# A change to a kernel

A Trainium2 kernel in Tile. Each change is traced through the code before it is run; then its result is given, and at the end why.

## The reference

~~~python
import numpy as np
import jax
import jax.numpy as jnp
def _softmax(x, axis=-1):
    return jax.nn.softmax(x, axis=axis)
def _gelu(x):
    return jax.nn.gelu(x, approximate=True)
def _silu(x):
    return jax.nn.silu(x)
def _sigmoid(x):
    return jax.nn.sigmoid(x)
def _layernorm(x, axis=-1, eps=1e-05):
    m = jnp.mean(x, axis=axis, keepdims=True)
    v = jnp.var(x, axis=axis, keepdims=True)
    return (x - m) / jnp.sqrt(v + eps)
def _scatter_add(tgt, idx, src, axis=0):
    return tgt.at[idx].add(src)
def _segment_sum(src, seg, n):
    return jax.ops.segment_sum(src, seg, n)
kernel_name = 'mk_macaron_d1_jaxref_r4_5a853a'
def setup_inputs(seed: int=0):
    np.random.seed(seed)
    _w = jnp.asarray
    def _L0_attn_setup():
        import jax, jax.numpy as jnp
        import numpy as np
        B, S, D, H = (2, 512, 256, 16)
        HD = D // H
        key = jax.random.key(seed)
        ks = jax.random.split(key, 5)
        return {'x': jax.random.normal(ks[0], (B, S, D), dtype=jnp.float32), 'qkv_w': jax.random.normal(ks[1], (3 * D, D), dtype=jnp.float32) * (1.0 / np.sqrt(D)), 'qkv_b': jax.random.normal(ks[2], (3 * D,), dtype=jnp.float32) * 0.02, 'proj_w': jax.random.normal(ks[3], (D, D), dtype=jnp.float32) * (1.0 / np.sqrt(D)), 'proj_b': jax.random.normal(ks[4], (D,), dtype=jnp.float32) * 0.02}
    _L0_attn_in = _L0_attn_setup()
    def _L0_ffn_setup():
        import jax, jax.numpy as jnp
        import numpy as np
        TOP_K = 4
        CAP_FACTOR = 4
        def swiglu(x, w1, w2, w3):
            return jax.nn.silu(x @ w1) * (x @ w3) @ w2
        key = jax.random.key(seed)
        ks = jax.random.split(key, 8)
        B, S, D, H, E = (2, 512, 256, 128, 32)
        Hs = 2 * H
        sd = lambda *sh: 1.0 / np.sqrt(sh[-2])
        x = jax.random.normal(ks[0], (B, S, D), dtype=jnp.float32)
        Wg = jax.random.normal(ks[1], (D, E), dtype=jnp.float32) * (1.0 / np.sqrt(D))
        W1 = jax.random.normal(ks[2], (E, D, H), dtype=jnp.float32) * (1.0 / np.sqrt(D))
        W3 = jax.random.normal(ks[3], (E, D, H), dtype=jnp.float32) * (1.0 / np.sqrt(D))
        W2 = jax.random.normal(ks[4], (E, H, D), dtype=jnp.float32) * (1.0 / np.sqrt(H))
        Ws1 = jax.random.normal(ks[5], (D, Hs), dtype=jnp.float32) * (1.0 / np.sqrt(D))
        Ws3 = jax.random.normal(ks[6], (D, Hs), dtype=jnp.float32) * (1.0 / np.sqrt(D))
        Ws2 = jax.random.normal(ks[7], (Hs, D), dtype=jnp.float32) * (1.0 / np.sqrt(Hs))
        return {'x': x, 'Wg': Wg, 'W1': W1, 'W2': W2, 'W3': W3, 'Ws1': Ws1, 'Ws2': Ws2, 'Ws3': Ws3}
    _L0_ffn_in = _L0_ffn_setup()
    _d = {'L0_attn_x': _L0_attn_in['x'], 'L0_attn_qkv_w': _L0_attn_in['qkv_w'], 'L0_attn_qkv_b': _L0_attn_in['qkv_b'], 'L0_attn_proj_w': _L0_attn_in['proj_w'], 'L0_attn_proj_b': _L0_attn_in['proj_b'], 'L0_ffn_Wg': _L0_ffn_in['Wg'], 'L0_ffn_W1': _L0_ffn_in['W1'], 'L0_ffn_W2': _L0_ffn_in['W2'], 'L0_ffn_W3': _L0_ffn_in['W3'], 'L0_ffn_Ws1': _L0_ffn_in['Ws1'], 'L0_ffn_Ws2': _L0_ffn_in['Ws2'], 'L0_ffn_Ws3': _L0_ffn_in['Ws3']}
    _x0 = _d['L0_attn_x']
    _d['L0_attn_x'] = jax.random.normal(jax.random.fold_in(jax.random.key(seed), 1), (1, 4096, 256), dtype=_x0.dtype)
    del _x0
    return _d
def reference(L0_attn_x, L0_attn_qkv_w, L0_attn_qkv_b, L0_attn_proj_w, L0_attn_proj_b, L0_ffn_Wg, L0_ffn_W1, L0_ffn_W2, L0_ffn_W3, L0_ffn_Ws1, L0_ffn_Ws2, L0_ffn_Ws3):
    def _L0_attn_ref(x, qkv_w, qkv_b, proj_w, proj_b):
        import jax, jax.numpy as jnp
        import numpy as np
        B, S, D, H = (2, 512, 256, 16)
        HD = D // H
        b, s, d = x.shape
        qkv = jnp.einsum('bsd,ed->bse', x, qkv_w) + qkv_b
        qkv = qkv.reshape(b, s, 3, H, HD)
        q = jnp.transpose(qkv[:, :, 0], (0, 2, 1, 3))
        k = jnp.transpose(qkv[:, :, 1], (0, 2, 1, 3))
        v = jnp.transpose(qkv[:, :, 2], (0, 2, 1, 3))
        scale = 1.0 / jnp.sqrt(jnp.asarray(HD, dtype=x.dtype))
        scores = jnp.einsum('bhqe,bhke->bhqk', q, k) * scale
        attn = jax.nn.softmax(scores, axis=-1)
        out = jnp.einsum('bhqk,bhke->bhqe', attn, v)
        out = jnp.transpose(out, (0, 2, 1, 3)).reshape(b, s, d)
        out = jnp.einsum('bsd,ed->bse', out, proj_w) + proj_b
        return out
    def _L0_ffn_ref(x, Wg, W1, W2, W3, Ws1, Ws2, Ws3):
        import jax, jax.numpy as jnp
        import numpy as np
        TOP_K = 4
        CAP_FACTOR = 4
        def swiglu(x, w1, w2, w3):
            return jax.nn.silu(x @ w1) * (x @ w3) @ w2
        B, S, D = x.shape
        E = Wg.shape[1]
        T = B * S
        xf = x.reshape(T, D)
        scores = jax.nn.softmax(xf @ Wg, axis=-1)
        weights, indices = jax.lax.top_k(scores, TOP_K)
        P = T * TOP_K
        pair_expert = indices.reshape(-1)
        pair_token = jnp.repeat(jnp.arange(T), TOP_K)
        pair_weight = weights.reshape(-1).astype(xf.dtype)
        C = CAP_FACTOR * P // E
        y = jnp.zeros_like(xf)
        for e in range(E):
            pos = jnp.nonzero(pair_expert == e, size=C, fill_value=P)[0]
            valid = pos < P
            safe = jnp.minimum(pos, P - 1)
            tok = jnp.where(valid, pair_token[safe], 0)
            w = jnp.where(valid, pair_weight[safe], 0.0)
            xg = xf[tok]
            out = swiglu(xg, W1[e], W2[e], W3[e]) * w[:, None]
            y = y.at[tok].add(out)
        z = swiglu(xf, Ws1, Ws2, Ws3)
        return (y + z).reshape(B, S, D)
    x = L0_attn_x
    x = x + 0.5 * _L0_ffn_ref(_layernorm(x, axis=-1), L0_ffn_Wg, L0_ffn_W1, L0_ffn_W2, L0_ffn_W3, L0_ffn_Ws1, L0_ffn_Ws2, L0_ffn_Ws3)
    x = x + _L0_attn_ref(_layernorm(x, axis=-1), L0_attn_qkv_w, L0_attn_qkv_b, L0_attn_proj_w, L0_attn_proj_b)
    x = x + 0.5 * _L0_ffn_ref(_layernorm(x, axis=-1), L0_ffn_Wg, L0_ffn_W1, L0_ffn_W2, L0_ffn_W3, L0_ffn_Ws1, L0_ffn_Ws2, L0_ffn_Ws3)
    return x
_drawn_inputs = setup_inputs
def setup_inputs(seed=0):
    import zlib
    import numpy as np
    out = dict(_drawn_inputs(seed))
    spreads = {}
    factors = {'L0_attn_proj_b': 3.162}
    for name, (base, spread) in spreads.items():
        noise = np.random.default_rng([zlib.crc32(name.encode()), seed]).standard_normal(out[name].shape)
        drawn = base * np.exp(spread * noise) if base else spread * noise
        out[name] = jnp.asarray(drawn.astype(out[name].dtype))
    for name, factor in factors.items():
        out[name] = (out[name] * factor).astype(out[name].dtype)
    return out
~~~

## The kernel

This version passes the check below. Parts that the changes do not touch are left out, as marked.

~~~python
from contextlib import ExitStack
import concourse.bass as bass
import concourse.tile as tile
from concourse import mybir
from concourse._compat import with_exitstack
from concourse.bass_isa import ReduceOp
from concourse.masks import make_identity, make_upper_triangular
F32 = mybir.dt.float32
I32 = mybir.dt.int32
U32 = mybir.dt.uint32
AF = mybir.ActivationFunctionType
ALU = mybir.AluOpType
AX = mybir.AxisListType
PSUM = bass.MemoryType.PSUM
DRAM = bass.MemoryType.DRAM
P = 128
T = 4096
D = 256
NT = T // P
NC = D // P
EPS = 1e-5
NH = 16
HD = 16
HP = 32
NG = NH * HP // P
HG = NH // NG
HV = HD + 1
QB = 512
QT = QB // P
NQB = T // QB
SCALE = 0.25
SAFE = 60.0
E = 32
K = 4
H = 128
# ... lines 36 to 42 stand in the diff
NSLOT = E * S0 + NOVMAX * BO
CLEARED = E * S0 + NOV * BO
LATER = (3, 4, 5, 6)
PIECES = 24
RW = D + 2 * K
KR = K + 1
BIG = float(1 << 20)
ORDERED = {getattr(mybir.EngineType, n) for n in ("PE", "Activation", "DVE", "SP")}
@with_exitstack
def kernel_body(
    ctx: ExitStack,
# ... lines 54 to 56 left out
    bqk: bass.AP,
    bv: bass.AP,
    wproj: bass.AP,
# ... lines 60 to 62 left out
    ws13: bass.AP,
    ws2: bass.AP,
    out: bass.AP,
):
    nc = tc.nc
    const = ctx.enter_context(tc.tile_pool(name="const", bufs=1))
    dram = ctx.enter_context(tc.tile_pool(name="dram", bufs=1, space=DRAM))
    x_in = x.rearrange("b (t p) d -> p (b t) d", p=P)
    x_out = out.rearrange("b (t p) d -> p (b t) d", p=P)
    xgs = [dram.tile([NSLOT + P, RW], F32, name=f"xg{i}") for i in range(2)]
    ys = dram.tile([NSLOT + T * KR, D], F32, name="ys")
    by_token = ys[NSLOT:, :].rearrange("(t p k) d -> p t k d", p=P, k=KR)
    x1 = dram.tile([T, D], F32, name="x1")
    x1_at = x1[:].rearrange("(t p) d -> p t d", p=P)
    xTd = dram.tile([len(LATER), P, NC * QB], F32, name="xTd")
    qd = dram.tile([NQB, NG // 2, 2 * HG, HV, QB], F32, name="qd")
    ident = const.tile([P, P], F32, name="ident")
    make_identity(nc, ident[:])
    before = const.tile([P, P], F32, name="before")
    make_upper_triangular(nc, before[:], val=1.0, diag=False)
    ones = const.tile([P, P], F32, name="ones")
    nc.gpsimd.memset(ones[:], 1.0)
    def iota(name, shape, pattern, base, step):
        t = const.tile(shape, F32, name=name)
        nc.gpsimd.iota(
            t[:], pattern, base=base, channel_multiplier=step, allow_small_or_imprecise_dtypes=True
        )
        return t
    iota_e = iota("iota_e", [P, E], [[1, E]], 0, 0)
    iota_b = iota("iota_b", [P, NOVMAX], [[1, NOVMAX]], 0, 0)
    iota_p = iota("iota_p", [P, 1], [[0, 1]], 0, 1)
# ... lines 94 to 118 stand in the diff
            st = pool.tile([P, 6], F32, tag="st", name="st")
            nc.vector.bn_stats(st[:], xt[:, i, :])
            nc.vector.bn_aggr(mv[:, i, :], st[:])
        ve = pool.tile([P, n], F32, tag="ve", name="ve")
        nc.vector.tensor_scalar(ve[:], mv[:, :, 1], EPS, None, ALU.add)
        r = pool.tile([P, n], F32, tag="r", name="r")
        r2 = pool.tile([P, n], F32, tag="r2", name="r2")
        nc.vector.tensor_scalar(
            r2[:].bitcast(I32), ve[:].bitcast(I32), 1, None, ALU.arith_shift_right
        )
        nc.vector.tensor_scalar(
            r[:].bitcast(I32), r2[:].bitcast(I32), -1.0, float(0x5F3759DF), ALU.mult, ALU.add
        )
        for _ in range(3):
            nc.vector.scalar_tensor_tensor(r2[:], r[:], -0.5, r[:], ALU.mult, ALU.mult)
            nc.vector.tensor_mul(r2[:], r2[:], ve[:])
            nc.vector.scalar_tensor_tensor(r[:], r2[:], 1.5, r[:], ALU.add, ALU.mult)
        yield
        if on_act:
            nc.vector.scalar_tensor_tensor(r2[:], mv[:, :, 0], -1.0, r[:], ALU.mult, ALU.mult)
        for i in range(n):
            if on_act:
                nc.scalar.activation(
                    xn[i], xt[:, i, :], AF.Identity, bias=r2[:, i : i + 1], scale=r[:, i : i + 1]
                )
            else:
                nc.vector.tensor_scalar(
                    xn[i], xt[:, i, :], mv[:, i, 0:1], r[:, i : i + 1], ALU.subtract, ALU.mult
                )
    def turned(pm, xn, n, xT, copy):
        for c in range(NC):
            for i0 in range(0, n, QT):
                tp = pm.tile([P, QB], F32, tag="m", name="tp")
                for i in range(QT):
                    nc.tensor.transpose(
                        tp[:, i * P : (i + 1) * P], xn[i0 + i][:, c * P : (c + 1) * P], ident[:]
                    )
# ... lines 156 to 165 stand in the diff
                t = keep.tile([P, m], F32, name=f"{name}{index}")
# ... lines 167 to 185 stand in the diff
            yield
            yield from turned(pm, rows, n, xT, self.copy)
            lg = pm.tile([P, n, E], F32, tag="m", name="lg")
            for t in range(n):
                for c in range(NC):
                    nc.tensor.matmul(
                        lg[:, t, :],
                        xT[:, c, t * P : (t + 1) * P],
                        wg_sb[:, c, :],
                        start=(c == 0),
                        stop=(c == NC - 1),
                    )
            red = tile([P, n], "red")
            sc = tile(shape, "sc")
            nc.vector.tensor_reduce(red[:], lg[:], AX.X, ALU.max)
# ... lines 201 to 204 left out
            nc.vector.tensor_reduce(den[:], sc[:], AX.X, ALU.add)
            nc.vector.reciprocal(den[:], den[:])
            nc.vector.tensor_tensor(sc[:], sc[:], over_e(den[:]), ALU.mult)
# ... lines 208 to 212 left out
            nc.vector.tensor_scalar(
                xr[:, :, D + K :], iota_y[:, :n, :], float(t0 * P * KR), None, ALU.add
            )
            idxf = xr[:, :, D : D + K]
            nc.vector.tensor_copy(idxf, idx[:, :, 0:K])
            yield
            hot = [tile(shape, f"hot{k}") for k in range(K)]
            mask = tile(shape, "mask")
            for k in range(K):
                nc.vector.tensor_tensor(
                    hot[k][:], over_t(iota_e[:]), over_e(idxf[:, :, k]), ALU.is_equal
# ... lines 224 to 238 left out
            nc.vector.tensor_copy(cum[:, 0, :], count[:])
# ... lines 240 to 253 left out
            begin, number, had = (self.given[:, i, ch, :] for i in range(3))
# ... lines 255 to 257 left out
            nc.vector.tensor_tensor_scan(end[:], ones[:, 0:E], number, total[:], ALU.mult, ALU.add)
# ... lines 259 to 262 left out
            nc.vector.tensor_scalar(
                anew[:], anew[:], float(BO), float(E * S0 - S0), ALU.mult, ALU.add
            )
            nc.vector.tensor_sub(anew[:], anew[:], shift[:])
            full = tile([P, E], "full")
            nc.vector.tensor_scalar(full[:], held[:], float(BO), float(S0), ALU.mult, ALU.add)
            behind = tile([P, E], "behind")
            nc.vector.tensor_sub(behind[:], shift[:], first[:])
            over = tile(shape, "over")
            nc.vector.tensor_scalar(over[:], pos[:], float(CAP), BIG, ALU.is_ge, ALU.mult)
            nc.vector.tensor_tensor(over[:], over[:], over_t(first[:]), ALU.add)
            step = tile(shape, "step")
            nc.vector.scalar_tensor_tensor(
                step[:], pos[:], float(S0), over_t(behind[:]), ALU.is_ge, ALU.mult
# ... lines 277 to 279 left out
            nc.vector.tensor_tensor(step[:], step[:], over_t(anew[:]), ALU.mult)
# ... lines 281 to 284 left out
            nc.vector.tensor_add(shift[:], shift[:], full[:])
            nc.vector.tensor_copy(held[:], need[:])
            yield
            slot = tile([P, n, K], "slot")
            for k in range(K):
                nc.vector.tensor_mul(hot[k][:], hot[k][:], pos[:])
                nc.vector.tensor_reduce(slot[:, :, k], hot[k][:], AX.X, ALU.add)
            beyond = tile([P, n, K], "beyond")
            nc.vector.tensor_scalar(beyond[:], slot[:], BIG, -BIG, ALU.is_ge, ALU.mult)
            nc.vector.tensor_add(self.sidx[:, chunk, :], slot[:], beyond[:])
            nc.vector.tensor_scalar(beyond[:], slot[:], BIG, 0.5, ALU.is_lt, ALU.mult)
            nc.vector.tensor_mul(self.wk[:, chunk, :], top[:, :, 0:K], beyond[:])
            group = f"scatter{self.index}"
            for t in range(n):
                for k in range(K):
                    ins = nc.gpsimd.indirect_dma_start(
                        out=self.xg[:],
                        out_offset=bass.IndirectOffsetOnAxis(
                            ap=self.sidx[:, t0 + t, k : k + 1], axis=0
                        ),
                        in_=xr[:, t, :],
                        in_offset=None,
                    ).ins
                    tc.declare_no_dep(ins, group=group, reason="rows of their own")
                    tc.add_to_no_dep_group(group, ins)
# ... lines 310 to 316 stand in the diff
                    for j in range(2):
                        ps = pm.tile([P, QB], F32, tag="m", name="sh_ps")
                        h0 = j * HS + hc * P
                        for c in range(NC):
                            nc.tensor.matmul(
                                ps[:],
                                ws13_sb[:, c, h0 : h0 + P],
                                xT[:, c, i0 * P : (i0 + QT) * P],
                                start=(c == 0),
                                stop=(c == NC - 1),
                            )
                        if j == 0:
                            th = pool.tile([P, QB], F32, tag="th", name="th")
                            nc.scalar.activation(th[:], ps[:], AF.Tanh, scale=0.5)
                            nc.vector.scalar_tensor_tensor(
                                u[:], th[:], 1.0, ps[:], ALU.add, ALU.mult
# ... lines 333 to 336 left out
                for i in range(0, QT, 2):
                    o = pm.tile([P, 2, D], F32, tag="m", name="so")
                    for j in range(2):
                        for hc in range(nh):
                            nc.tensor.matmul(
                                o[:, j, :],
                                hT[:, hc, (i + j) * P : (i + j + 1) * P],
                                ws2_sb[:, hc, :],
                                start=(hc == 0),
                                stop=(hc == nh - 1),
                            )
                    t = i0 + i
                    nc.vector.scalar_tensor_tensor(
# ... lines 350 to 357 stand in the diff
            for hc in range(nh):
                pair = []
                for j in range(2):
                    ps = pm.tile([P, QB], F32, tag="m", name="sh_ps")
                    h0 = j * HS + hc * P
                    for c in range(NC):
                        nc.tensor.matmul(
                            ps[:],
                            ws13_sb[:, c, h0 : h0 + P],
                            xT[:, c, :],
                            start=(c == 0),
                            stop=(c == NC - 1),
                        )
                    pair.append(ps)
                th = pool.tile([P, QB], F32, tag="th", name="th", bufs=2 * bufs - 2)
# ... lines 373 to 375 left out
            hT = pool.tile([P, nh, QB], F32, tag="shT", name="shT", bufs=bufs)
            for hc, (th, h1, h3) in enumerate(made):
                u = pool.tile([P, QB], F32, tag="u", name="u")
                nc.vector.scalar_tensor_tensor(u[:], th[:], 1.0, h1[:], ALU.add, ALU.mult)
                nc.vector.tensor_mul(hT[:, hc, :], u[:], h3[:])
            yield
            for i in range(0, QT, 2):
                o = pm.tile([P, 2, D], F32, tag="m", name="so")
                for j in range(2):
                    for hc in range(nh):
                        nc.tensor.matmul(
                            o[:, j, :],
                            hT[:, hc, (i + j) * P : (i + j + 1) * P],
                            ws2_sb[:, hc, :],
                            start=(hc == 0),
                            stop=(hc == nh - 1),
                        )
                part = xt[:, i : i + 2, :]
                nc.vector.scalar_tensor_tensor(part, o[:], 0.25, part, ALU.mult, ALU.add)
            nc.sync.dma_start(by_token[:, t0 : t0 + QT, K, :], xt)
            yield
        def low(self, pool):
            least = pool.tile([P, 1], F32, name="least", bufs=1)
            nc.vector.tensor_reduce(least[:], self.count[:], AX.X, ALU.min)
            flag = pool.tile([P, 1], I32, name="low", bufs=1)
# ... lines 401 to 407 stand in the diff
                at[:],
                [[0, E], [P, n]],
                base=0,
                channel_multiplier=1,
                allow_small_or_imprecise_dtypes=True,
            )
            row = pool.tile(shape, F32, name="low_row", bufs=1)
            nc.gpsimd.iota(
                row[:],
                [[S0, E], [P, n]],
# ... lines 418 to 421 left out
            count = self.count[:].unsqueeze(2).to_broadcast(shape)
            nc.vector.tensor_tensor(at[:], at[:], count, ALU.is_lt)
            nc.vector.tensor_scalar(at[:], at[:], float(NSLOT), None, ALU.mult)
            nc.vector.tensor_add(row[:], row[:], at[:])
            away = pool.tile([P, 1], F32, name="low_away", bufs=1)
            nc.vector.tensor_scalar(away[:], iota_p[:], float(NSLOT), None, ALU.add)
# ... lines 428 to 431 left out
            for i in range(E * n):
                nc.gpsimd.indirect_dma_start(
                    out=self.xg[:],
# ... lines 435 to 438 left out
        def experts(self, low=None):
            if low is not None:
                few = nc.values_load(low[0:1, 0:1], min_val=0, max_val=1)
                with tc.If(few > 0), tc.tile_pool(name="low", bufs=1) as pool:
                    self.clear_low(pool)
            with (
                tc.tile_pool(name=f"expert{self.index}", bufs=3, reuse_waits="tile") as pool,
                tc.tile_pool(name=f"ps_t{self.index}", bufs=2, space=PSUM) as ps_t,
                tc.tile_pool(name=f"ps_h{self.index}", bufs=4, space=PSUM) as ps_h,
                tc.tile_pool(name=f"ps_o{self.index}", bufs=2, space=PSUM) as ps_o,
            ):
                ps = (ps_t, ps_h, ps_o)
                with tc.manual_schedule(engines=ORDERED):
                    blocks = []
                    for e in range(E):
                        blocks.append(("expert", e))
                        blocks += [
                            ("more", b) for b in range(e * NOV // E, (e + 1) * NOV // E)
                        ]
                    self.run_blocks(blocks, pool, ps)
                    large = nc.values_load(self.more[0:1, 0:1], min_val=0, max_val=1)
                    with tc.If(large > 0):
                        self.clear_rest(pool, ps_t, self.halves)
                        self.run_blocks([("more", b) for b in range(NOV, NOVMAX)], pool, ps)
        def share_out(self, pool, pm, scratch):
            def tile(n, name, dtype=F32, pool=pool):
                name = f"{name}_{self.index}"
                return pool.tile([P, n], dtype, tag=name, name=name, bufs=1)
# ... lines 467 to 481 left out
            nch = P // E
# ... lines 483 to 511 left out
        def clear_rest(self, pool, ps_t, halves):
            nch = P // E
# ... lines 514 to 552 left out
        def run_blocks(self, blocks, pool, ps):
# ... lines 554 to 557 left out
            def rows(i):
# ... lines 559 to 587 left out
        def load_rows(self, kind, i, pool):
# ... lines 589 to 595 left out
            rows = self.xg[r : r + n * P, :].rearrange("(p i) d -> p i d", p=P)
# ... lines 597 to 600 left out
        def turn(self, b, pool, ps_t):
            n, xb = b["n"], b["xb"]
            xT = pool.tile([P, NC, S0], F32, tag="xT", name="xT", bufs=2)
# ... lines 604 to 624 left out
            b["xT"], b["toi"] = xT, toi
        def first_half(self, b, pool, ps_h):
            w, xT, n = b["w"], b["xT"], b["n"]
            h = []
            for j in range(2):
                ps = ps_h.tile([P, S0], F32, tag="h", name="h")
                for c in range(NC):
                    nc.tensor.matmul(
                        ps[:, : n * P],
                        w[:, (j * NC + c) * H : (j * NC + c + 1) * H],
                        xT[:, c, : n * P],
                        start=(c == 0),
                        stop=(c == NC - 1),
                    )
                h.append(ps)
            s1 = pool.tile([P, S0], F32, tag="s1", name="s1", bufs=2)
            nc.scalar.activation(s1[:, : n * P], h[0][:, : n * P], AF.Silu)
            hT = pool.tile([P, S0], F32, tag="hT", name="hT", bufs=2)
            nc.vector.tensor_mul(hT[:, : n * P], s1[:, : n * P], h[1][:, : n * P])
            b["hT"] = hT
        def second_half(self, b, pool, ps_o):
            w2, hT, n = b["w"][:, 2 * NC * H :], b["hT"], b["n"]
            yb = pool.tile([P, S0 // P, D], F32, tag="yb", name="yb", bufs=6)
            group = f"send{self.index}"
            for i0 in range(0, n, 2):
                m = min(2, n - i0)
                o = ps_o.tile([P, 2, D], F32, tag="o", name="o")
                for i in range(m):
                    nc.tensor.matmul(
                        o[:, i, :], hT[:, (i0 + i) * P : (i0 + i + 1) * P], w2, start=True, stop=True
                    )
                if i0 % 4:
                    nc.scalar.copy(yb[:, i0 : i0 + m, :], o[:, :m, :])
                else:
                    nc.vector.tensor_copy(yb[:, i0 : i0 + m, :], o[:, :m, :])
            for i in range(n):
# ... lines 661 to 666 left out
                tc.declare_no_dep(ins, group=group, reason="rows of their own")
                tc.add_to_no_dep_group(group, ins)
        def finished(self, pool, t, xt):
            y = pool.tile([P, KR, D], F32, tag="y", name="y")
            nc.sync.dma_start(y[:], by_token[:, t, :, :])
            self.add_up(y, t, xt)
        def add_up(self, y, t, xt):
            for k in range(K):
                nc.vector.scalar_tensor_tensor(
                    xt,
                    y[:, k, :],
                    self.wk[:, t, k : k + 1],
                    y[:, K, :] if k == 0 else xt,
                    ALU.mult,
# ... lines 681 to 687 stand in the diff
            tc.manual_schedule(engines=ORDERED),
        ):
# ... lines 690 to 732 stand in the diff
                        h * QT,
                        pool,
                        pm,
                    )
            half = halves()
            late = []
            def finish():
# ... lines 740 to 754 stand in the diff
                next(two, None)
                if ch + 2 < nch:
# ... lines 757 to 764 stand in the diff
                next(it)
                next(it)
                finish()
                late.append(it)
            finish()
        return flag
    def projections(layer, side):
        keep, kT, v = side
        norm = keep.tile([P, 2, NQB], F32, name="norm")
        sums = keep.tile([P, NC, NQB], F32, name="sums")
        with (
            tc.tile_pool(name="proj", bufs=2, reuse_waits="tile") as pool,
            tc.tile_pool(name="ps_p", bufs=8, space=PSUM) as pm,
            tc.manual_schedule(engines=ORDERED),
        ):
            wqk_sb = pool.tile([P, NC, 2, NG // 2, P], F32, name="wqk_sb", bufs=1)
            for cc in range(NC):
                for a in range(2):
                    for g in range(NG):
                        h, i = divmod(g, 2)
                        first_col = (a * NG + g) * P
                        nc.scalar.dma_start(
                            wqk_sb[:, cc, a, h].rearrange("p (j i d) -> p i j d", j=HG, i=2)[:, i],
                            wqkv[
                                cc * P : (cc + 1) * P, first_col : first_col + P
                            ].rearrange("p (j r) -> p j r", j=HG)[:, :, :HD],
# ... lines 791 to 793 left out
            nc.vector.stream_shuffle(
                swapped[:], bqk_sb[:], [(r + HD) % HP for r in range(HP)]
            )
            by_half = "p (a h i) -> p a h i"
            first_bias = bqk_sb[:].rearrange(by_half, a=2, i=2)[:, :, :, 0]
            second_bias = swapped[:].rearrange(by_half, a=2, i=2)[:, :, :, 1]
            high_half = pool.tile([P, 1], F32, name="high_half", bufs=1)
            nc.vector.tensor_scalar(high_half[:], low_half[:], -1.0, 1.0, ALU.mult, ALU.add)
            nc.vector.tensor_scalar(bias_sb[:], first_bias, low_half[:], None, ALU.mult)
            nc.vector.scalar_tensor_tensor(
                bias_sb[:], second_bias, high_half[:], bias_sb[:], ALU.mult, ALU.add
            )
            one_row = pool.tile([P, 1], F32, name="one_row", bufs=1)
            nc.vector.tensor_scalar(one_row[:], behind[:], SCALE, None, ALU.mult)
            wv_sb = pool.tile([P, NC, NH, HD], F32, name="wv_sb", bufs=1)
            for c in range(NC):
                nc.scalar.dma_start(
                    wv_sb[:, c],
                    wqkv[c * P : (c + 1) * P, 2 * NG * P :].rearrange(
                        "p (h r) -> p h r", r=HP
                    )[:, :, :HD],
                )
            bv_sb = pool.tile([1, NH, HD], F32, name="bv_sb", bufs=1)
            nc.scalar.dma_start(bv_sb[:], bv.rearrange("o (h r) -> o h r", r=HP)[:, :, :HD])
            bproj_sb = pool.tile([P, D], F32, name="bproj_sb", bufs=1)
            nc.scalar.dma_start(bproj_sb[:], bproj.to_broadcast([P, D]))
            nc.vector.memset(v[:, :, :, HD : HD + 1], 1.0)
# ... lines 821 to 825 left out
            def begin(c):
                xt = pool.tile([P, QT, D], F32, tag="x", name="xt")
# ... lines 828 to 832 left out
                rows = [xn[:, i, :] for i in range(QT)]
# ... lines 834 to 887 left out
            def values(c, xT):
                for t in range(0, QT, 2):
# ... lines 890 to 906 left out
                    t0 = c * QT + t
# ... lines 908 to 913 left out
            rows = begin(0)
            for c in range(NQB):
                xT = pool.tile([P, NC, QB], F32, tag="xT", name="xT")
# ... lines 917 to 928 left out
                if c + 1 < NQB:
                    rows = begin(c + 1)
# ... lines 931 to 970 left out
            shift = small.tile([P, 1], F32, name="shift")
            nc.vector.tensor_scalar(shift[:], top[:, 0:1], -1.0, SAFE, ALU.mult, ALU.add)
            nc.vector.tensor_scalar(shift[:], shift[:], 0.0, -4 * SAFE, ALU.min, ALU.max)
            low = small.tile([P, 1], F32, name="low")
# ... lines 975 to 977 left out
            flag = small.tile([P, 1], I32, name="flag")
# ... lines 979 to 985 left out
    def take_maxima(kT):
        with (
            tc.tile_pool(name="maxima", bufs=2, reuse_waits="tile") as pool,
            tc.tile_pool(name="ps_x", bufs=3, space=PSUM) as ps_x,
        ):
            for b in range(NQB):
                for g in range(NG):
                    q = pool.tile([P, QB], F32, tag="q", name="q")
                    nc.vector.memset(q[:], 0.0)
                    read_queries(q, b, g)
                    most = pool.tile([P, QB], F32, tag="most", name="most")
                    for t in range(QT):
                        neg = pool.tile([P, P], F32, tag="neg", name="neg")
                        nc.gpsimd.memset(neg[:], 0.0)
                        for j in range(HG):
                            rows = slice(j * HP, (j + 1) * HP)
                            part = pool.tile([P, NQB // 2], F32, tag="part", name="part")
                            for i in range(NQB // 2):
                                ps = ps_x.tile([P, 2, QB], F32, tag="s", name="max_ps")
                                for a in range(2):
                                    k0 = (2 * i + a) * QB
                                    nc.tensor.matmul(
                                        ps[:, a, :],
                                        q[rows, t * P : (t + 1) * P],
                                        kT[rows, g, k0 : k0 + QB],
                                        start=True,
                                        stop=True,
                                    )
                                nc.vector.tensor_reduce(
                                    part[:, i : i + 1], ps[:], AX.XY, ALU.max
                                )
                            col = j * HP + HD
                            nc.vector.tensor_reduce(
                                neg[:, col : col + 1], part[:], AX.X, ALU.max, negate=True
                            )
                        tp = ps_x.tile([P, P], F32, tag="m", name="neg_ps", bufs=1)
                        nc.tensor.transpose(tp[:], neg[:], ident[:])
                        cols = slice(t * P, (t + 1) * P)
                        nc.vector.tensor_copy(most[:, cols], tp[:])
                    for j in range(HG):
                        r = j * HP + HD
                        nc.sync.dma_start(
                            qd[b, g // 2, 2 * j + g % 2, HD : HD + 1, :], most[r : r + 1, :]
                        )
    class Banks:
        RING = 6
        def __init__(self, pool):
            self.all = pool.tile([P, self.RING + 2, QB], F32, name="banks")
            self.next = 0
            self.turn = 0
            self.over = False
            self.lent = 0
# ... lines 1038 to 1041 left out
        def tile(self, shape, dtype, tag, name):
            self.lent = 1
            if self.over:
                self.next = (self.next + 1) % (self.RING + 2)
            bank = self.all[:, self.next if self.over else self.other(), :]
            n = 1
            for m in shape[1:]:
                n *= m
            names = "abcd"[: len(shape) - 1]
            sizes = dict(zip(names, shape[1:]))
            return bank[:, :n].rearrange(f"p ({' '.join(names)}) -> p {' '.join(names)}", **sizes)
# ... lines 1053 to 1069 left out
    def attention(layer, kT, v, shift, keep):
        steps = [(b, g, t) for b in range(NQB) for g in range(NG) for t in range(NT)]
        later = {}
        qs, xs, outs = {}, {}, {}
        with (
            tc.tile_pool(name="attend", bufs=2, reuse_waits="tile") as pool,
            tc.tile_pool(name="ps_a", bufs=1, space=PSUM) as ps_a,
            tc.manual_schedule(engines=ORDERED),
        ):
# ... lines 1079 to 1093 left out
            def scores(b, g, t):
                banks, runs = pm.scores()
                q = qs[b, g]
                for j in range(HG):
                    rows = slice(j * HP, (j + 1) * HP)
# ... lines 1099 to 1159 left out
            def front(b):
# ... lines 1161 to 1165 left out
                def both():
                    xt = xs[b]
# ... lines 1168 to 1200 left out
            for n, (b, g, t) in enumerate(steps):
                if t == 0 and n + NT < len(steps):
                    nb, ng, _ = steps[n + NT]
# ... lines 1204 to 1220 left out
            def half(b, xt, xT):
# ... lines 1222 to 1231 left out
            def go_on(b, pieces=1):
                for _ in range(pieces):
                    next(halves[b])
# ... lines 1235 to 1237 left out
            route = layer.route(last, xs[last], pool, pm)
            next(route)
            next(route)
            go_on(last - 1)
            go_on(LATER[0])
            for _ in range(NC + 1):
                next(route)
            go_on(LATER[0])
            go_on(LATER[1])
            for _ in range(3):
                next(route)
            go_on(LATER[0])
            for _ in range(2):
                next(route)
            half(last, xs[last][:], layer.xT)
            rest = [*LATER[1:-1], last]
            go_on(rest[0])
            layer.share_out(keep, pm, pool)
            for b, after in zip(rest, rest[1:]):
                go_on(after, 2)
                go_on(b)
            go_on(rest[-1])
    of_head = const.tile([P, HG, HP // HG], F32, name="of_head")
    nc.gpsimd.memset(of_head[:], 1.0)
    for base, step, sign in ((0, -HP, 1), (HD - 1, HP, -1)):
        nc.gpsimd.affine_select(
            of_head[:],
            of_head[:],
            pattern=[[step, HG], [0, HP // HG]],
# ... lines 1267 to 1271 left out
    of_both = const.tile([P, 2, HG, HP // HG], F32, name="of_both")
    nc.gpsimd.memset(of_both[:], 1.0)
    for base, step, sign in ((0, -1, 1), (HD - 1, 1, -1)):
        nc.gpsimd.affine_select(
            of_both[:],
            of_both[:],
            pattern=[[step * HD, 2], [step * HP, HG], [0, HP // HG]],
# ... lines 1279 to 1283 left out
    of_half = of_both[:].rearrange("p i j r -> p (i j r)")
    rows = const.tile([P, HG], F32, name="rows")
    nc.gpsimd.memset(rows[:], 1.0 / SCALE)
    nc.gpsimd.affine_select(
        rows[:],
        rows[:],
        pattern=[[-HP, HG]],
        compare_op=ALU.is_equal,
        fill=0.0,
# ... lines 1293 to 1316 stand in the diff
        tc.manual_schedule(engines=ORDERED),
    ):
        ready = []
        for t in range(NT):
            xt = pool.tile([P, D], F32, tag="x", name="xt")
            layer.finished(pool, t, xt[:])
            ready.append(xt)
            if t >= 4:
                nc.scalar.dma_start(x_out[:, t - 4, :], ready[t - 4][:])
        for t in range(NT - 4, NT):
            nc.scalar.dma_start(x_out[:, t, :], ready[t][:])
_OUTS = [((1, T, D), "float32")]
def _laid_out(np, i):
    w = np.zeros((3, NH, HP, D), np.float32)
    w[:, :, :HD] = i["L0_attn_qkv_w"].reshape(3, NH, HD, D)
    b = np.zeros((3, NH, HP), np.float32)
    b[:, :, :HD] = i["L0_attn_qkv_b"].reshape(3, NH, HD)
    b[1:, :, HD] = 1.0
    pw = np.zeros((NH, HP, D), np.float32)
    pw[:, :HD] = i["L0_attn_proj_w"].T.reshape(NH, HD, D)
    def by_partition(a):
        return a.reshape(E, NC, P, H).transpose(0, 2, 1, 3).reshape(E, P, NC * H)
    return {
        "x": i["L0_attn_x"],
        "wqkv": w.reshape(3 * NH * HP, D).T,
        "bqk": b[:2].reshape(2 * NG, P).T,
        "bv": b[2].reshape(1, NH * HP),
        "wproj": pw.reshape(NH * HP, D),
        "bproj": i["L0_attn_proj_b"].reshape(1, D),
# ... lines 1346 to 1348 left out
        ).reshape(E * P, 2 * NC * H + D),
        "ws13": np.concatenate([i["L0_ffn_Ws1"], i["L0_ffn_Ws3"]], axis=1),
        "ws2": i["L0_ffn_Ws2"],
    }
def kernel(**inputs):
# ... lines 1354 to 1361 left out
    for name, a in laid_out.items():
        a = _np.ascontiguousarray(a)
        arrays[f"in_{name}_dram"] = a
        args.append(
            nc.dram_tensor(
                f"in_{name}_dram", a.shape, _mybir.dt.from_np(a.dtype), kind="ExternalInput"
            ).ap()
        )
    for i, (shape, dtype) in enumerate(_OUTS):
        dt = _mybir.dt.from_np(_np.dtype(dtype))
        args.append(nc.dram_tensor(f"out_{i}_dram", shape, dt, kind="ExternalOutput").ap())
# ... lines 1373 to 1377 left out
~~~

## The check

Each version is built for the chip and then run in the instruction-level simulator with its race detector on. The run must end, and the outputs must be finite and agree with the reference within bounds. A version can fail by a data race, a semaphore race, a deadlock, NaN or inf, wrong values, a read of memory that it has not written, or a refusal by the build. The simulator fills memory that was never written with NaN and refuses most reads of bytes that still belong to an earlier tile. Tile gives a tile its slot at its first write; tiles of one tag take their slots in the order in which the code first writes them, while other ready work may be reordered; a deadlock over slots is found when the kernel is built. The race detector takes semaphore waits and drains, with what follows from them, as order. Queue order serves between TensorE's matmuls and transposes, except in the row-tile case below; on another engine it does not order a compute instruction's write after an earlier compute instruction's read, whatever the distance. It also counts as data races, when nothing orders them, two engines on one PSUM bank and 32-partition quadrant, reads included; two matmuls from different row tiles of one tiling mode into one bank and quadrant; and two Pool instructions in which different Q7 cores both read or both write the same 16 partitions, the cores being counted from each operand's start partition. A wait on an engine's compute instruction covers its earlier compute instructions. Most reads of SBUF or PSUM bytes last written under another tensor's name are refused, padding included.

## Change 1, to the kernel above

~~~diff
--- before.py
+++ after.py
@@ -36,7 +36,7 @@
 HS = 256
 CAP = 4 * T * K // E
 S0 = 512
-LOW = 256
+LOW = 320
 BO = 128
 NOV = 24
 NOVMAX = 112
@@ -94,25 +94,28 @@
     iota_s = iota("iota_s", [P, S0 // P], [[1, S0 // P]], 0, S0 // P)
     iota_y = iota("iota_y", [P, 2 * QT, K], [[P * KR, 2 * QT], [1, K]], NSLOT, KR)
     first = const.tile([P, E], F32, name="first")
-    nc.vector.tensor_scalar(first[:], iota_e[:], float(S0), None, ALU.mult)
     zeros = const.tile([P, RW], F32, name="zeros")
     nc.vector.memset(zeros[:], 0.0)
     wg_sb = const.tile([P, NC, E], F32, name="wg_sb")
     nc.scalar.dma_start(wg_sb[:], wg.rearrange("(c p) e -> p c e", p=P))
     ws13_sb = const.tile([P, NC, 2 * HS], F32, name="ws13_sb")
-    nc.scalar.dma_start(ws13_sb[:], ws13.rearrange("(c p) h -> p c h", p=P))
     ws2_sb = const.tile([P, HS // P, D], F32, name="ws2_sb")
-    nc.scalar.dma_start(ws2_sb[:], ws2.rearrange("(c p) d -> p c d", p=P))
     wproj_sb = const.tile([P, NG // 2, D], F32, name="wproj_sb")
-    for i in range(2):
-        for j in range(HG):
-            r = j * HP + i * HD
-            nc.scalar.dma_start(
-                wproj_sb[r : r + HD, :, :],
-                wproj.rearrange("(h i j r) d -> i j r h d", i=2, j=HG, r=HP)[i, j, :HD],
-            )
     bqk_sb = const.tile([P, 2 * NG], F32, name="bqk_sb")
-    nc.scalar.dma_start(bqk_sb[:], bqk)
+    behind = const.tile([P, 1], F32, name="behind")
+    low_half = const.tile([P, 1], F32, name="low_half")
+    def load_shared():
+        nc.sync.dma_start(ws13_sb[:], ws13.rearrange("(c p) h -> p c h", p=P))
+        nc.sync.dma_start(ws2_sb[:], ws2.rearrange("(c p) d -> p c d", p=P))
+    def load_rest():
+        for i in range(2):
+            for j in range(HG):
+                r = j * HP + i * HD
+                nc.sync.dma_start(
+                    wproj_sb[r : r + HD, :, :],
+                    wproj.rearrange("(h i j r) d -> i j r h d", i=2, j=HG, r=HP)[i, j, :HD],
+                )
+        nc.sync.dma_start(bqk_sb[:], bqk)
     def normalize(pool, xt, xn, n, on_act=False):
         mv = pool.tile([P, n, 2], F32, tag="mv", name="mv")
         for i in range(n):
@@ -156,10 +159,10 @@
                 copy(xT[:, c, i0 * P : (i0 + QT) * P], tp[:])
                 yield
     class Layer:
-        def __init__(self, index, keep, n, copy):
-            self.index, self.n, self.copy = index, n, copy
+        def __init__(self, index, keep, sizes, copy):
+            self.index, self.sizes, self.copy = index, sizes, copy
             self.xg = xgs[index]
-            self.nch = NT // n
+            self.nch = -(-len(sizes) // (P // E)) * (P // E)
             self.wk = keep.tile([P, NT, K], F32, name=f"wk{index}")
             self.sidx = keep.tile([P, NT, K], I32, name=f"sidx{index}")
             for name, m in (("count", E), ("held", E), ("total", 1), ("shift", E)):
@@ -167,19 +170,22 @@
                 nc.vector.memset(t[:], 0.0)
                 setattr(self, name, t)
             self.given = keep.tile([P, 3, self.nch, E], F32, name=f"given{index}")
+            if len(sizes) < self.nch:
+                nc.vector.memset(self.given[:, :, len(sizes) :, :], 0.0)
         def route(self, ch, xt, pool, pm):
-            n, t0 = self.n, ch * self.n
+            n, t0 = self.sizes[ch], sum(self.sizes[:ch])
+            alike = self.sizes.count(n)
             count, held, total, shift = self.count, self.held, self.total, self.shift
             chunk = slice(t0, t0 + n)
             shape = [P, n, E]
             def tile(shape, name, dtype=F32, bufs=1):
-                return pool.tile(shape, dtype, tag=name, name=name, bufs=bufs)
+                return pool.tile(shape, dtype, tag=f"{name}{n}", name=name, bufs=bufs)
             def over_e(a):
                 return a.unsqueeze(2).to_broadcast(shape)
             def over_t(a):
                 return a.unsqueeze(1).to_broadcast(shape)
-            xr = tile([P, n, RW], "xr", bufs=3 if self.index == 0 else 2)
-            xT = tile([P, NC, n * P], "xT", bufs=self.nch if self.index == 0 else 1)
+            xr = tile([P, n, RW], "xr", bufs=min(3, alike) if self.index == 0 else 2)
+            xT = tile([P, NC, n * P], "xT", bufs=alike if self.index == 0 else 1)
             self.xT = xT
             rows = [xr[:, i, 0:D] for i in range(n)]
             yield from normalize(pool, xt, rows, n, on_act=self.index == 0)
@@ -310,7 +316,7 @@
             yield
         def shared(self, ch, xt, xT, pool, pm):
             nh = HS // P
-            for i0 in range(0, self.n, QT):
+            for i0 in range(0, self.sizes[ch], QT):
                 hT = pool.tile([P, nh, QB], F32, tag="shT", name="shT")
                 for hc in range(nh):
                     u = pool.tile([P, QB], F32, tag="u", name="u")
@@ -350,8 +356,8 @@
                         xt[:, t : t + 2, :], o[:], 0.25, xt[:, t : t + 2, :], ALU.mult, ALU.add
                     )
                     yield
-            t0 = ch * self.n
-            nc.sync.dma_start(by_token[:, t0 : t0 + self.n, K, :], xt[:])
+            t0 = sum(self.sizes[:ch])
+            nc.sync.dma_start(by_token[:, t0 : t0 + self.sizes[ch], K, :], xt[:])
         def shared_half(self, xt, xT, t0, pool, pm, bufs=3):
             nh = HS // P
             made = []
@@ -401,7 +407,7 @@
             nc.vector.tensor_scalar(flag[:], least[:], float(LOW), None, ALU.is_lt)
             return flag
         def clear_low(self, pool):
-            n = LOW // P
+            n = -(-LOW // P)
             shape = [P, E, n]
             at = pool.tile(shape, F32, name="at", bufs=1)
             nc.gpsimd.iota(
@@ -681,7 +687,6 @@
                     ALU.add,
                 )
     def first_front(layer, keep):
-        n = layer.n
         with (
             tc.tile_pool(name="front", bufs=2) as pool,
             tc.tile_pool(name="ps_f", bufs=8, space=PSUM) as pm,
@@ -690,43 +695,47 @@
             rows = 8
             zero = pool.tile([P, rows * RW], F32, name="zero", bufs=1)
             nc.vector.memset(zero[:], 0.0)
-            nch = layer.nch
+            sizes = layer.sizes
+            nch = len(sizes)
             xts = [
-                pool.tile([P, n, D], F32, tag="x", name="xt", bufs=nch) for _ in range(nch)
+                pool.tile([P, n, D], F32, tag=f"x{n}", name="xt", bufs=sizes.count(n))
+                for n in sizes
             ]
             def load(ch, m):
-                for i in range(0, n, m):
-                    t = ch * n + i
+                for i in range(0, sizes[ch], m):
+                    t = sum(sizes[:ch]) + i
                     nc.sync.dma_start(xts[ch][:, i : i + m, :], x_in[:, t : t + m, :])
             load(0, 2)
-            load(1, n)
+            load(1, sizes[1])
             xg = xgs[0]
             for e in range(E):
                 nc.sync.dma_start(
-                    xg[e * S0 + LOW : (e + 1) * S0, :].rearrange("(p r) d -> p (r d)", p=P),
-                    zero[:, : (S0 - LOW) // P * RW],
-                )
+                    xg[e * S0 + LOW : (e + 1) * S0, :].rearrange("(p r) d -> p (r d)", p=P // 2),
+                    zero[: P // 2, : (S0 - LOW) // (P // 2) * RW],
+                )
+                if e == E // 4:
+                    load(2, sizes[2])
             for r in range(E * S0, CLEARED, rows * P):
                 nc.sync.dma_start(
                     xg[r : r + rows * P, :].rearrange("(p r) d -> p (r d)", p=P), zero[:]
                 )
-            for ch in range(2, nch):
-                load(ch, n)
-            nc.sync.dma_start(
-                qd[:].rearrange("b h k r q -> (b h k) r q")[:, HD, :], zero[:, :QB]
-            )
+            load_shared()
+            for ch in range(3, nch):
+                load(ch, sizes[ch])
+            load_rest()
             routes = [layer.route(ch, xts[ch], pool, pm) for ch in range(nch)]
             xTs = []
             def go_on(ch, pieces):
                 for _ in range(pieces):
                     next(routes[ch])
-            turns = NC * n // QT
+            def turns(ch):
+                return NC * sizes[ch] // QT
             def norm(ch):
                 go_on(ch, 2)
                 xTs.append(layer.xT)
             def halves():
-                for h in range(NT // QT):
-                    ch, i = divmod(h, n // QT)
+                places = [(ch, i) for ch, n in enumerate(sizes) for i in range(n // QT)]
+                for h, (ch, i) in enumerate(places):
                     yield layer.shared_half(
                         xts[ch][:, i * QT : (i + 1) * QT, :],
                         xTs[ch][:, :, i * QB : (i + 1) * QB],
@@ -740,15 +749,17 @@
                 while late:
                     next(late.pop(0))
             norm(0)
-            go_on(0, turns)
+            go_on(0, turns(0))
+            nc.vector.tensor_scalar(first[:], iota_e[:], float(S0), None, ALU.mult)
             norm(1)
             for ch in range(nch):
                 go_on(ch, 1)
                 if ch + 1 < nch:
-                    go_on(ch + 1, turns)
+                    go_on(ch + 1, turns(ch + 1))
                 finish()
                 go_on(ch, 2)
-                one, two = (next(half), next(half)) if ch > 0 else (iter(()), iter(()))
+                m = (0, 0, 1, 2, 2)[ch]
+                one, two = [next(half) if i < m else iter(()) for i in range(2)]
                 next(one, None)
                 go_on(ch, 3)
                 next(one, None)
@@ -757,8 +768,9 @@
                     norm(ch + 2)
                 next(one, None)
                 next(two, None)
-                if ch > 0:
+                if m > 1:
                     late.append(two)
+            sum_rows()
             flag = layer.low(keep)
             layer.share_out(keep, pm, pool)
             for it in half:
@@ -1293,24 +1305,26 @@
         base=-HD,
         channel_multiplier=1,
     )
-    behind = const.tile([P, 1], F32, name="behind")
-    nc.vector.tensor_reduce(behind[:], rows[:], AX.X, ALU.add)
-    low_half = const.tile([P, 1], F32, name="low_half")
-    nc.vector.tensor_reduce(low_half[:], of_head[:, :, 0], AX.X, ALU.add)
-    with tc.tile_pool(name="keep0", bufs=1) as keep:
-        layer = Layer(0, keep, 2 * QT, nc.scalar.copy)
-        low = first_front(layer, keep)
-        layer.experts(low)
-        side = ctx.enter_context(tc.tile_pool(name="side", bufs=1, side="right"))
-        with tc.tile_pool(name="kv", bufs=1, side="right", reuse_waits="tile") as kv:
+    def sum_rows():
+        nc.vector.tensor_reduce(behind[:], rows[:], AX.X, ALU.add)
+        nc.vector.tensor_reduce(low_half[:], of_head[:, :, 0], AX.X, ALU.add)
+    with ExitStack() as later:
+        with tc.tile_pool(name="keep0", bufs=1) as keep:
+            layer = Layer(0, keep, [QT, QT, 2 * QT, 2 * QT, 2 * QT], nc.scalar.copy)
+            low = first_front(layer, keep)
+            layer.experts(low)
+            side = ctx.enter_context(tc.tile_pool(name="side", bufs=1, side="right"))
+            kv = later.enter_context(
+                tc.tile_pool(name="kv", bufs=1, side="right", reuse_waits="tile")
+            )
             kT = kv.tile([P, NG, T], F32, name="kT")
             v = kv.tile([P, NT, NH, HV], F32, name="v")
             shift, flag = projections(layer, (side, kT, v))
-            large = nc.values_load(flag[0:1, 0:1], min_val=0, max_val=1)
-            with tc.If(large > 0):
-                take_maxima(kT)
-            layer = Layer(1, side, QT, nc.vector.tensor_copy)
-            attention(layer, kT, v, shift, side)
+        large = nc.values_load(flag[0:1, 0:1], min_val=0, max_val=1)
+        with tc.If(large > 0):
+            take_maxima(kT)
+        layer = Layer(1, side, [QT] * NQB, nc.vector.tensor_copy)
+        attention(layer, kT, v, shift, side)
     layer.experts()
     with (
         tc.tile_pool(name="last", bufs=6, reuse_waits="tile") as pool,
~~~

### Trace

1. The hunks in order.
 - `LOW` goes 256 to 320.
 - The setup loses its writes of `first`, `ws13_sb`, `ws2_sb`, `wproj_sb` and `bqk_sb`. The loads move into `load_shared` and `load_rest` on `nc.sync`. `behind` and `low_half` are declared early.
 - `Layer` takes `sizes`; `nch` is rounded up to a multiple of 4; `given` gets a memset of its padding; route tags carry `n`; `xr` and `xT` bufs follow `alike`.
 - `shared` uses `sizes`; `clear_low` rounds `n` up.
 - `first_front`: per-size `x` tags, a 64-partition zero fill of `xg`, moved loads, the `qd` row `HD` fill deleted, `turns(ch)`, `places`, `m`, `first` written late, `sum_rows()`.
 - The end: `kv` enters `later`, and `keep0` closes before `take_maxima` and `attention`.

2. `LOW = 320`. Does the new fill cover its range? S0 - LOW = 192 rows; p=64 gives r = 3, so the DRAM side is [64, 3*264 = 792]. The source is `zero[:64, :192 // 64 * 264]` = [64, 792], inside the 8*264 columns. For e=0 rows 320..511 are zeroed, for e=31 rows 16192..16383. The overflow loop runs r = 16384, 17408, 18432 up to 19456, as before. This closes for the printed fill.

3. Rows 0..319 of an expert are filled by tokens when its count is at least 320; otherwise the flag `float(LOW), None, ALU.is_lt` leads to `clear_low`. There n = 3, covering rows 0..383. Would rows 320..383 lose a token? Rows below the count are displaced by `at * NSLOT` toward the spare rows, so only rows at or above the count are cleared. The loop `range(E * n)` follows n. This closes.

4. `sizes = [4, 4, 8, 8, 8]`, sum 32 = NT. `nch = -(-5 // 4) * 4` = 8, so `given` is [P, 3, 8, 32]. Chunks 5..7 have no route, and `nc.vector.memset(self.given[:, :, len(sizes) :, :], 0.0)` writes them. Most of `share_out` is left out; the padded entries carry number 0. For layer 1, eight sizes give nch 8 and no padding.

5. Tags in `route`. `xr4` has 2 bufs for chunks 0 and 1; `xr8` has min(3, 3) for chunks 2 to 4; `xT4` has 2 and `xT8` 3. No slot is reused among these, so `xTs[ch]` read late by `shared_half` still holds its chunk. The one-buf scratch tags are reused chunk after chunk, in the order the code writes them. Chunk ch+1 only does its `norm` and its turns while ch is between pieces, and its `lg` onward comes after ch's last piece. No slot waits on a later writer. `iota_y[:, :n, :]` with n=4 starts at t0*P*KR, so t0 = 0, 4, 8, 16, 24 give the right tokens.

6. Space. `xr` grows from 24 to 32 rows of 1056 bytes, 8448 bytes. The n=4 scratch adds 512 bytes per [P, 4, 32] tile. `x` and `xT` stay at 32 KiB each. Printed front tiles, constants and keep tiles stand near 170 KiB, far from the roughly 208 KiB that the Trainium skill's SBUF page gives as usable. The full total cannot be formed from the printed lines; nothing printed comes near the limit.

7. The generators. `m = (0, 0, 1, 2, 2)[ch]`. At ch=2, `one` is place (0,0); at ch=3 they are (1,0) and (2,0); at ch=4, (2,1) and (3,0). The tail loop `for it in half` takes (3,1), (4,0), (4,1). Each `xTs` entry was appended by `norm` beforehand: `norm(2)` runs in trip 0, `norm(3)` in trip 1, `norm(4)` in trip 2. With m=1, `two` is an empty iterator with a default in `next(two, None)`, and `late` is not appended. At m=2 the pattern is the old one. `turns(ch)` = 2*4//4 = 2 or 4, matching `turned`'s yields. This closes.

8. The late constants. `first` is written on DVE after `go_on(0, turns(0))`; its printed readers, `behind[:], shift[:], first[:]` and `over_t(first[:])`, lie in later pieces of route 0. `behind` and `low_half` are read in `projections`, after `sum_rows()` ran in `first_front`. `rows` inside `sum_rows` is the const tile of the enclosing body; the local `rows = 8` of `first_front` does not reach it. `ws13_sb` is loaded before its first matmul at ch=2, with Tile's dependency. `bqk_sb` and `wproj_sb` are loaded by `load_rest`. All five moved writes still exist under their names.

9. The scopes. `keep0` is on the left and `side` and `kv` on the right, so closing `keep0` first breaks no stack. Layer 0's `wk` was last needed in projections and its `sidx` in the routes of `first_front`, both inside the `with`. Layer 1 makes its own in `side`. This closes on the printed lines.

10. The deleted block: `qd[:].rearrange("b h k r q -> (b h k) r q")[:, HD, :], zero[:, :QB]`. `qd` is [8, 2, 8, 17, 512]; (b h k) is 8*2*8 = 128, so this one DMA wrote row 16 of every head and block. Who writes row 16 now? `load_rest` holds only `wproj_sb` and `bqk_sb`; `load_shared` only the shared weights. No added line names `qd`.

11. The one other printed writer is `qd[b, g // 2, 2 * j + g % 2, HD : HD + 1, :]` in `take_maxima`, under `tc.If(large > 0)`. That branch is taken only when the flag from `projections` says the scores are large. Could `projections` write row 16 with the queries? The query weights are packed by `"p (j i d) -> p i j d"` with `[:, :, :HD]`: 4*2*16 = 128 output rows exactly, with no row for index 16. A query result then holds 16 rows per head, and (j i) matches `2 * j + g % 2`. The storing lines, 834 to 887, are left out, so a separate write of row 16 there cannot be excluded.

12. Is row 16 read? `one_row` is `behind * SCALE`, which is 1 at partitions j*32+16: the matching ones row for the keys. The query's row 16 is thus the per-query offset, -max after `take_maxima` and 0 from the fill otherwise. `HV = HD + 1` rows in `qd` exist for this, and `scores` takes 32 rows per head, `slice(j * HP, (j + 1) * HP)`, so row 16 is in the contraction. `read_queries` is left out, but the offset that `take_maxima` stores only has an effect if attention loads that row from `qd`. In the ordinary branch those bytes were never written, and `take_maxima` itself would meet them through `read_queries` first if it loads the row.

13. The effect. Never-written DRAM is filled with NaN. The load brings NaN into q at partitions 16, 48, 80, 112, the matmul with the ones row makes every score of that head NaN, and the exponentials and output follow. No semaphore or slot is involved, so nothing earlier stops the run.

14. Weighing. Steps 2 to 9 close on printed lines, with `share_out` unseen. The one open fault is the lost zero fill, which bears on every schedule when the large branch is not taken. It rests on the unseen store not covering row 16, which the packed layout supports. The forecast is NaN on the way through attention, with a refusal of an unwritten read as the near alternative.

Verdict before the run: it produces NaN or inf (chance of passing: 24 in 100).

### Result

The version produced NaN or inf.

~~~text
NonfiniteError: qd_65 has 512 nan elements, 5.88235294117647%
~~~

## Trying a fix

Step 10 found this fault. The message's 512 elements are one `QB`-wide row, and 5.88235294117647% is 1 of `HV` = 17 rows, so row 16 of a single head's block in `qd` is NaN. The deleted zero fill must return while `zero` is alive.

~~~diff
--- before.py
+++ after.py
@@ -724,4 +724,7 @@
                 load(ch, sizes[ch])
             load_rest()
+            nc.sync.dma_start(
+                qd[:].rearrange("b h k r q -> (b h k) r q")[:, HD, :], zero[:, :QB]
+            )
             routes = [layer.route(ch, xts[ch], pool, pm) for ch in range(nch)]
             xTs = []
~~~

The DMA writes 128 rows of 512 zeros, row 16 of every head and block, from the unchanged `zero` tile before any query is read. It adds no tile and no slot. What remains is a fault that the NaN hid in attention or later, such as the closing of `keep0` before `attention`; the printed lines show none, and layer 0 already ran without a message. Chance of passing: 88 in 100.

The patched version passed the check.

The pass bears out the lost fill and gives no sign of a second fault in this check; the patched version was not run on a chip. The message counts 512 of 8704 elements, the size of one block of 17 rows; all 128 rows of index 16 had lost their fill. The patch cures the fault and gives up only that deletion. The DMA could also stand before `load_shared()`, where `zero` is alive too.

## Why change 1 failed

The deciding rule is the check's: never-written memory holds NaN. Before the change one unconditional DMA from the zeroed tile wrote the row, and Tile ordered the later reads after it; the branch in `take_maxima` only replaced those zeros when taken.

On a chip (not run) the row would hold leftover HBM bytes. By the code it is the per-query offset, multiplied by the keys' ones row. A moderate finite offset would cancel in softmax, but NaN or a huge value would not, so a chip could be harmed.

The trace in hindsight. Steps 10 to 12 decided it. Step 13 is false in "nothing earlier stops the run": the run ended on `qd` itself, so the NaN scores and output that it describes were not reached. The result settles step 11's doubt: no left-out store had written row 16 in the slice read. The other counts recompute: 192 rows, r = 3, 8448 bytes, `nch` = 8, eight places. Step 6's "near 170 KiB" was an estimate that the printed lines cannot confirm. Steps 4, 11 and 12 leaned on left-out lines and said so. The patched version keeps every other part of the change.

To carry over. When a change moves or deletes setup writes, match each removed write with its new place, or show that nothing reads those bytes before another write. For a tile written in parts, check that on every path to a read the bytes read have been written; a write in a branch that may not be taken does not serve a read outside it.
